# A change to a kernel

A Trainium2 kernel in raw Bass. Each change is traced through the code before it is run; then its result is given, and at the end why.

## The inputs

The reference program's inputs, by name, type and shape:

~~~text
x: float32 [4, 512, 512]
ctx_1024: float32 [4, 512, 256]
L0_attn_weight_qkv: float32 [768, 512]
L0_attn_weight_proj: float32 [512, 512]
L0_xattn_in_proj_w: float32 [512, 256]
L0_xattn_conv_w: float32 [512, 4]
L0_xattn_conv_b: float32 [512]
L0_xattn_x_proj_w: float32 [48, 512]
L0_xattn_dt_proj_w: float32 [512, 16]
L0_xattn_dt_proj_b: float32 [512]
L0_xattn_A_log: float32 [512, 16]
L0_xattn_D: float32 [512]
L0_ffn_lut: float32 [16]
L0_ffn_gate_idx: int32 [1376, 512]
L0_ffn_up_idx: int32 [1376, 512]
L0_ffn_down_idx: int32 [512, 1376]
~~~

## The kernel

This version passes the check below. Parts that the changes do not touch are left out, as marked.

~~~python
import concourse.bass as bass
from concourse import mybir
from contextlib import ExitStack
S, L, H = 4, 512, 512
QT, HD = 4, 32
DM, DI, DS, DR, TAPS = 256, 512, 16, 16, 4
P = 128
LQ = L // S
ET = DI // P
HT = H // P
CR = 4
DR_RING = 6
ST_RING = 6
F = 1376
FT = -(-F // P)
FLAST = F - (FT - 1) * P
EPS = 1e-5
MASKED = -1e30
def decoder_kernel(nc, xT, x, ctxT, wqkvT, wpT, ipT, chan, xpT, dtT, lut, idx, ident_c, headsum_c, spread_c,
                   pick_c, out):
    f32, bf16, i32 = mybir.dt.float32, mybir.dt.bfloat16, mybir.dt.int32
    ALU, ACT, AX = mybir.AluOpType, mybir.ActivationFunctionType, mybir.AxisListType
    x1_scratch = nc.dram_tensor("x1_scratch", [S, L, H], f32, kind="Internal").ap()
    y_scratch = nc.dram_tensor("y_scratch", [S, DI, L], f32, kind="Internal").ap()
    c_scratch = nc.dram_tensor("c_scratch", [S, DS, L], f32, kind="Internal").ap()
    x2_scratch = nc.dram_tensor("x2_scratch", [S, L, H], f32, kind="Internal").ap()
    wd_scratch = nc.dram_tensor("wd_scratch", [FT, P, H], f32, kind="Internal").ap()
    top = ExitStack()
    with top:
        def sem(name, ctx=top):
            return ctx.enter_context(nc.semaphore(name))
        ident = top.enter_context(nc.sbuf_tensor("ident", [P, P], f32))
        banks = top.enter_context(nc.psum_tensor("banks", [P, 8, 512], f32))
        stats = top.enter_context(nc.sbuf_tensor("stats", [P, 4, 6], f32))
        meanvar = top.enter_context(nc.sbuf_tensor("meanvar", [P, 4, 2], f32))
        vareps = top.enter_context(nc.sbuf_tensor("vareps", [P, 4], f32))
        rstd = top.enter_context(nc.sbuf_tensor("rstd", [P, 4], f32))
        shift = top.enter_context(nc.sbuf_tensor("shift", [P, 4], f32))
        minus_half = top.enter_context(nc.sbuf_tensor("minus_half", [P, 4], f32))
        stage1(nc, top, ident, banks, (stats, meanvar, vareps, rstd, shift, minus_half), xT, x, ctxT, wqkvT, wpT,
               ipT, chan, xpT, dtT, ident_c, x1_scratch, y_scratch, c_scratch)
        stage234(nc, top, ident, banks, (stats, meanvar, vareps, rstd, shift, minus_half), lut, idx,
                 x1_scratch, y_scratch, x2_scratch, wd_scratch, out)
def stage1(nc, top, ident, banks, ln, xT, x, ctxT, wqkvT, wpT, ipT, chan, xpT, dtT, ident_c, x1_scratch,
           y_scratch, c_scratch):
    f32 = mybir.dt.float32
    ALU, ACT, AX = mybir.AluOpType, mybir.ActivationFunctionType, mybir.AxisListType
    stats, meanvar, vareps, rstd, shift, minus_half = ln
    ctx = ExitStack()
    with ctx:
        def sb(name, shape, dt=f32):
            return ctx.enter_context(nc.sbuf_tensor(name, shape, dt))
        def sem(name):
            return ctx.enter_context(nc.semaphore(name))
        NH = 4 * QT
        wqkv = sb("wqkv", [P, HT, 6 * P])
        wp = sb("wp", [P, QT, H])
        ip = sb("ip", [P, DM // P, DI])
        ch = sb("ch", [P, ET, TAPS + 3 + DS])
        xp_w = sb("xp_w", [P, ET, 3 * DS])
        dt_w = sb("dt_w", [DR, DI])
        negA = sb("negA", [P, ET, DS])
        ctx_sb = sb("ctx_sb", [P, DM // P, L])
        xT_sb = sb("xT_sb", [P, HT, S, LQ])
        x_sb = sb("x_sb", [P, S, H])
        q = sb("q", [P, S, H])
        kv = sb("kv", [P, S, 2 * P])
        prod_a = sb("prod_a", [P, 4, H])
        prod_b = sb("prod_b", [P, 3, H])
        score = sb("score", [P, S, S, NH])
        prob = sb("prob", [P, S, S, NH])
        rowmax = sb("rowmax", [P, S, NH])
        rowsum = sb("rowsum", [P, S, NH])
        rowinv = sb("rowinv", [P, S, NH])
        attT = sb("attT", [P, S, QT, LQ])
        conv_in = sb("conv_in", [P, ET, TAPS - 1 + L])
        conv_acc = sb("conv_acc", [P, ET, L])
        expneg = sb("expneg", [P, ET, L])
        u = sb("u", [P, 2, ET, L])
        delta = sb("delta", [P, 2, ET, L])
        bc_rows = sb("bc_rows", [2 * DS, L])
        dt_lo = sb("dt_lo", [DR, L])
        BT = sb("BT", [P, 2, S, DS])
        duT = sb("duT", [P, S, DI])
        scaled = sb("scaled", [P, 2, S, DI])
        crep = sb("crep", [P, CR, L])
        decay = sb("decay", [P, DR_RING, L])
        state = sb("state", [P, ST_RING, L])
        relu = conv_in[:, :, TAPS - 1:]
        du = expneg
        conv_w = lambda et, j: ch[:, et, j:j + 1]
        conv_b = lambda et: ch[:, et, TAPS:TAPS + 1]
        dt_b = lambda et: ch[:, et, TAPS + 1:TAPS + 2]
        skip_d = lambda et: ch[:, et, TAPS + 2:TAPS + 3]
        a_log = ch[:, :, TAPS + 3:TAPS + 3 + DS]
        (ip_in, ch_in, wqkv_in, w_in, ctx_in, xT_in, x_in, negA_ready, setup_done, half_ready, inproj_out, xp_ready,
         conv_tap, u_ready, xproj_out, bc_ready, bt_out, bt_ready, delta_out, abs_ready, expneg_ready, relu_ready,
         onep_ready, ln_ready, corr_ready, base_ready, delta_ready, du_ready, duT_out, duT_ready, scaled_ready,
         decay_ready, dbu_out, scan_ready, hc_ready, nsum_done, y_ready, kv_out, kv_ready, q_out, q_ready, prod_ready,
         score_ready, max_ready, sub_ready, exp_ready, sum_ready, inv_ready, prob_ready, pv_step, att_out, attT_ready,
         proj_out, res_ready, stat_ready, mv_ready, ve_ready, rstd_ready, shift_ready, x1_ready, c_stored, x1_out,
         y_out) = [sem(n) for n in (
             "ip_in ch_in wqkv_in w_in ctx_in xT_in x_in negA_ready setup_done half_ready inproj_out xp_ready "
             "conv_tap u_ready xproj_out bc_ready bt_out bt_ready delta_out abs_ready expneg_ready relu_ready "
             "onep_ready ln_ready corr_ready base_ready delta_ready du_ready duT_out duT_ready scaled_ready "
             "decay_ready dbu_out scan_ready hc_ready nsum_done y_ready kv_out kv_ready q_out q_ready prod_ready "
             "score_ready max_ready sub_ready exp_ready sum_ready inv_ready prob_ready pv_step att_out attT_ready "
             "proj_out res_ready stat_ready mv_ready ve_ready rstd_ready shift_ready x1_ready c_stored x1_out "
             "y_out").split()]
        crep_in = [sem(f"crep_in{r}") for r in range(CR)]
        UN = DS * ET
        UNITS = S * UN
        LAG = 4
        N_W = 4
        DOWN = (3, 2, 1, 0)
        nth = lambda s: S - 1 - s
        PV = ([(3, j) for j in range(4)] + [(3, "half"), (3, "sum")] + [(2, j) for j in range(3)]
              + [(2, "half"), (2, "sum")] + [(1, 0), (1, 1), (1, "sum"), (0, 0)])
        PV_DONE = {3: PV.index((3, "sum")) + 1, 2: PV.index((2, "sum")) + 1, 1: PV.index((1, "sum")) + 1,
                   0: len(PV)}
        N_PV = len(PV)
        CONV = [(0, 0), (0, 1), (1, 0), (1, 1), (0, 2), (2, 0), (0, 3), (2, 1), (1, 2), (3, 0), (1, 3), (3, 1), (2, 2),
                (2, 3), (3, 2), (3, 3)]
        conv_count = lambda j, et: CONV.index((j, et)) + 1
        RAMP_JOBS = ([("in", 0, et) for et in range(ET)] + [("kv", 0, s) for s in range(S)] + [("q", 0, 3)]
                     + [("xp", 0, 0), ("bt", 0, 0)] + [("dt", 0, et) for et in range(ET)]
                     + [("q", 0, 2), ("q", 0, 1), ("q", 0, 0)] + [("duT", 0, lc) for lc in range(S)])
        EARLY_ATT = {(2, 0): 3, (2, 2): 2, (3, 0): 1, (3, 2): 0}
        JOBS_AT = {(0, 1): ("in", 0), (0, 3): ("in", 1), (1, 1): ("in", 2), (1, 3): ("in", 3),
# ... lines 130 to 133 left out
                   (10, 1): ("proj", 3), (11, 1): ("proj", 2), (12, 1): ("proj", 1), (13, 1): ("proj", 0),
                   (13, 3): ("duT", 0), (14, 0): ("duT", 1), (14, 1): ("duT", 2), (14, 2): ("duT", 3),
                   (15, 0): ("att", 3), (15, 1): ("att", 2), (15, 2): ("att", 1), (15, 3): ("att", 0)}
        def jobs_of(b, n, et):
            out = []
            if b == 0 and (n, et) in EARLY_ATT:
                out.append(("att", 0, EARLY_ATT[n, et]))
            if (n, et) in JOBS_AT:
                kind, i = JOBS_AT[n, et]
                if kind == "proj":
                    out.append((kind, b, i))
                elif b + 1 < S:
                    out.append((kind, b + 1, i))
            return out
        ORDERED = RAMP_JOBS + [job for b in range(S) for n in range(DS) for et in range(ET) for job in jobs_of(b, n, et)]
        bank_of = lambda job: 2 + ORDERED.index(job) % 2
        with nc.Block() as block:
            @block.sync
            def _(sp):
                def load_ctx(m):
                    if m:
                        sp.wait_ge(inproj_out, ET * m)
                    sp.dma_start(ctx_sb[:], ctxT.rearrange("(t p) (b l) -> p t b l", p=P, b=S)[:, :, m, :])\
                        .then_inc(ctx_in, 16)
                def load_xT(c):
                    if c:
                        sp.wait_ge(q_out, S * c)
                        sp.wait_ge(kv_out, S * c)
                    for t in range(HT):
                        source = xT.rearrange("(t p) (s c l) -> t p s c l", p=P, s=S, c=S)[t, :, :, c, :]
                        sp.dma_start(xT_sb[:, t], source).then_inc(xT_in, 16)
                def load_x(c):
                    if c:
                        sp.wait_ge(x1_out, 16 * c)
                    sp.dma_start(x_sb[:], x.rearrange("s (c p) h -> p s c h", p=P)[:, :, c, :]).then_inc(x_in, 16)
                def store_c(m):
                    sp.wait_ge(bc_ready, 2 * m + 1)
                    sp.dma_start(c_scratch[m], bc_rows[DS:2 * DS, :]).then_inc(c_stored, 16)
                def repeat_c(g):
                    m, n = divmod(g, DS)
                    if n == 0:
                        sp.wait_ge(c_stored, 16 * (m + 1))
                    if g >= CR:
                        sp.wait_ge(hc_ready, ET * (g - CR) + ET)
                    sp.dma_start(crep[:, g % CR, :], c_scratch[m, n:n + 1, :].to_broadcast([P, L]))\
                        .then_inc(crep_in[g % CR], 16)
                def store_x1(c):
                    sp.wait_ge(x1_ready, S * c + S)
                    sp.dma_start(x1_scratch.rearrange("s (c p) h -> p s c h", p=P)[:, :, c, :], x_sb[:])\
                        .then_inc(x1_out, 16)
                def store_y(m):
                    sp.wait_ge(y_ready, ET * m + ET)
                    sp.dma_start(y_scratch.rearrange("b (t p) l -> p b t l", p=P)[:, m], u[:, m % 2])\
                        .then_inc(y_out, 16)
# ... lines 188 to 195 left out
                for b in range(S):
                    for n in range(DS):
                        g = DS * b + n + CR - 1
                        if n == 0:
                            if b == 0:
                                load_xT(1)
                            else:
                                store_x1(b - 1)
                        if n == 1 and b:
                            load_x(b)
                            store_y(b - 1)
                        if n == 3 and b + 2 < S:
                            load_ctx(b + 2)
                        if n == 6 and b + 1 < S:
                            store_c(b + 1)
                        if n == 11 and b + 2 < S:
                            load_xT(b + 2)
                        if g < DS * S:
# ... lines 214 to 217 left out
                sp.wait_ge(y_out, 16 * S)
            @block.tensor
            def _(pe):
                mm = nc.tensor.matmul
                def wait_for_bank(job):
                    at = ORDERED.index(job)
# ... lines 224 to 236 left out
                    elif kind == "dt":
                        pe.wait_ge(relu_ready, ET * m + i + 1)
                    elif kind == "duT":
                        pe.wait_ge(duT_ready, S * m + i + 1)
                    elif kind == "att":
                        pe.wait_ge(attT_ready, S * m + nth(i) + 1)
                    else:
                        pe.wait_ge(res_ready, S * m + nth(i) + 1)
                def in_proj(m, et, bank):
                    if et == 0:
                        pe.wait_ge(ctx_in, 16 * m + 16)
                    for t in range(DM // P):
                        last = mm(banks[:, bank, :], ip[:, t, et * P:(et + 1) * P], ctx_sb[:, t, :],
                                  start=t == 0, stop=t == DM // P - 1)
                    last.then_inc(inproj_out, 1)
                def project_kv(c, s, bank):
                    if s == 0:
                        pe.wait_ge(xT_in, 64 * c + 64)
                        pe.wait_ge(wqkv_in, 16)
                    for t in range(HT):
                        last = mm(banks[:, bank, 0:2 * P], xT_sb[:, t, s, :], wqkv[:, t, QT * P:6 * P],
                                  start=t == 0, stop=t == HT - 1)
                    last.then_inc(kv_out, 1)
                def project_q(c, s, bank):
                    for t in range(HT):
                        last = mm(banks[:, bank, :], xT_sb[:, t, s, :], wqkv[:, t, 0:QT * P],
                                  start=t == 0, stop=t == HT - 1)
                    last.then_inc(q_out, 1)
                def x_proj(m, bank):
                    pe.wait_ge(w_in, 16 * N_W)
                    pe.wait_ge(u_ready, ET * m + ET)
                    for et in range(ET):
                        last = mm(banks[0:3 * DS, bank, :], xp_w[:, et, :], u[:, m % 2, et, :],
                                  start=et == 0, stop=et == ET - 1)
                    last.then_inc(xproj_out, 1)
                def b_transposed(m, bank):
                    pe.wait_ge(bc_ready, 2 * m + 1)
                    for lc in range(S):
                        last = nc.tensor.transpose(banks[:, bank, lc * DS:(lc + 1) * DS],
                                                   bc_rows[0:DS, lc * LQ:(lc + 1) * LQ], ident[0:DS, 0:DS])
                    last.then_inc(bt_out, 1)
                def delta_mm(m, et, bank):
                    pe.wait_ge(bc_ready, 2 * m + 2)
                    mm(banks[:, bank, :], dt_w[:, et * P:(et + 1) * P], dt_lo[:], start=True, stop=True)\
                        .then_inc(delta_out, 1)
                def du_transposed(m, lc, bank):
                    pe.wait_ge(du_ready, ET * m + ET)
                    for et in range(ET):
                        last = nc.tensor.transpose(banks[:, bank, et * P:(et + 1) * P],
                                                   du[:, et, lc * LQ:(lc + 1) * LQ], ident[:])
                    last.then_inc(duT_out, 1)
                def attention_transposed(c, s, bank):
                    pe.wait_ge(pv_step, N_PV * c + PV_DONE[s])
                    for t in range(QT):
                        last = nc.tensor.transpose(banks[:, bank, t * LQ:(t + 1) * LQ], q[:, s, t * P:(t + 1) * P],
                                                   ident[:])
                    last.then_inc(att_out, 1)
                def project(c, s, bank):
                    pe.wait_ge(attT_ready, S * c + nth(s) + 1)
                    for t in range(QT):
                        last = mm(banks[:, bank, :], attT[:, s, t, :], wp[:, t, :], start=t == 0, stop=t == QT - 1)
                    last.then_inc(proj_out, 1)
                def do_job(job):
                    kind, m, i = job
                    wait_for_bank(job)
                    bank = bank_of(job)
                    if kind == "in":
                        in_proj(m, i, bank)
                    elif kind == "kv":
                        project_kv(m, i, bank)
                    elif kind == "q":
                        project_q(m, i, bank)
                    elif kind == "xp":
                        x_proj(m, bank)
                    elif kind == "bt":
                        b_transposed(m, bank)
                    elif kind == "dt":
                        delta_mm(m, i, bank)
                    elif kind == "duT":
                        du_transposed(m, i, bank)
                    elif kind == "att":
                        attention_transposed(m, i, bank)
                    else:
                        project(m, i, bank)
                def input_transposed(k):
                    g, et = divmod(k, ET)
                    if et == 0:
                        pe.wait_ge(scaled_ready, S * g + S)
                    if k >= 2:
                        pe.wait_ge(scan_ready, k - 1)
                    for lc in range(S):
                        last = nc.tensor.transpose(banks[:, k % 2, lc * LQ:(lc + 1) * LQ],
                                                   scaled[:, g % 2, lc, et * P:(et + 1) * P], ident[:])
                    last.then_inc(dbu_out, 1)
                def add_to_sum(k):
                    b, n, et = k // UN, k // ET % DS, k % ET
                    if n == 0 and b:
                        pe.wait_ge(y_ready, ET * (b - 1) + et + 1)
                    pe.wait_ge(hc_ready, k + 1)
                    mm(banks[:, 4 + et, :], ident[:], state[:, k % ST_RING, :], start=n == 0, stop=n == DS - 1)\
                        .then_inc(nsum_done, 1)
                pe.wait_ge(ip_in, 16)
                for job in RAMP_JOBS:
                    do_job(job)
                for k in range(UNITS):
                    input_transposed(k)
                    for job in jobs_of(k // UN, k // ET % DS, k % ET):
                        do_job(job)
                    if k >= LAG:
                        add_to_sum(k - LAG)
                for k in range(UNITS - LAG, UNITS):
                    add_to_sum(k)
            @block.scalar
            def _(act):
                A = nc.scalar.activation
                act.dma_start(ch[:], chan).then_inc(ch_in, 16)
                act.dma_start(wqkv[:], wqkvT.rearrange("(t p) n -> p t n", p=P)).then_inc(wqkv_in, 16)
                act.dma_start(xp_w[:], xpT.rearrange("(t p) n -> p t n", p=P)).then_inc(w_in, 16)
                act.dma_start(dt_w[:], dtT).then_inc(w_in, 16)
                act.dma_start(ident[:], ident_c).then_inc(w_in, 16)
                act.dma_start(wp[:], wpT.rearrange("(t p) n -> p t n", p=P)).then_inc(w_in, 16)
                act.wait_ge(ch_in, 16)
                A(negA[:], a_log, ACT.Exp).then_inc(negA_ready, 1)
                def keep_in(m, et):
                    if et == 0 and m:
                        act.wait_ge(delta_ready, ET * m)
                    act.wait_ge(inproj_out, ET * m + et + 1)
                    A(conv_in[:, et, TAPS - 1:], banks[:, bank_of(("in", m, et)), :], ACT.Copy).then_inc(xp_ready, 1)
                def keep_kv(c, s):
                    if s == 0 and c:
                        act.wait_ge(pv_step, N_PV * c)
                    act.wait_ge(kv_out, S * c + s + 1)
                    A(kv[:, s, :], banks[:, bank_of(("kv", c, s)), 0:2 * P], ACT.Copy).then_inc(kv_ready, 1)
                def keep_q(c, s):
                    if s == S - 1 and c:
                        act.wait_ge(att_out, S * c)
                    act.wait_ge(q_out, S * c + nth(s) + 1)
                    A(q[:, s, :], banks[:, bank_of(("q", c, s)), :], ACT.Copy).then_inc(q_ready, 1)
                def silu_u(m):
                    if m >= 2:
                        act.wait_ge(y_out, 16 * (m - 1))
                    for et in range(ET):
                        act.wait_ge(conv_tap, 16 * m + conv_count(TAPS - 1, et))
                        A(u[:, m % 2, et, :], conv_acc[:, et, :], ACT.Silu).then_inc(u_ready, 1)
                def keep_bc(m):
                    bank = bank_of(("xp", m, 0))
                    if m:
                        act.wait_ge(c_stored, 16 * m)
                        act.wait_ge(bt_out, m)
                    act.wait_ge(xproj_out, m + 1)
                    A(bc_rows[:], banks[0:2 * DS, bank, :], ACT.Copy).then_inc(bc_ready, 1)
                    A(dt_lo[:], banks[2 * DS:3 * DS, bank, :], ACT.Copy).then_inc(bc_ready, 1)
                def keep_bt(m):
                    act.wait_ge(bt_out, m + 1)
                    A(BT[:, m % 2].rearrange("p c n -> p (c n)"), banks[:, bank_of(("bt", m, 0)), 0:S * DS], ACT.Copy)\
                        .then_inc(bt_ready, 1)
                def absolute(m, et):
                    if et == 0 and m:
                        act.wait_ge(duT_out, S * m)
                    act.wait_ge(delta_out, ET * m + et + 1)
                    A(expneg[:, et, :], banks[:, bank_of(("dt", m, et)), :], ACT.Abs, bias=dt_b(et))\
                        .then_inc(abs_ready, 1)
                def exp_negative(m):
                    act.wait_ge(abs_ready, ET * m + ET)
                    A(expneg[:], expneg[:], ACT.Exp, scale=-1.0).then_inc(expneg_ready, 1)
                def log_onep(m):
                    act.wait_ge(onep_ready, m + 1)
                    A(delta[:, m % 2], conv_acc[:], ACT.Ln).then_inc(ln_ready, 1)
                def keep_duT(m, lc):
                    if lc == 0 and m:
                        act.wait_ge(scaled_ready, S * DS * m)
                    act.wait_ge(duT_out, S * m + lc + 1)
                    A(duT[:, lc, :], banks[:, bank_of(("duT", m, lc)), :], ACT.Copy).then_inc(duT_ready, 1)
                def exp_scores(c):
                    act.wait_ge(sub_ready, c + 1)
                    A(prob[:], prob[:], ACT.Exp, scale=float(HD) ** -0.5).then_inc(exp_ready, 1)
                def keep_attT(c, s):
                    if s == S - 1 and c:
                        act.wait_ge(proj_out, S * c)
                    act.wait_ge(att_out, S * c + nth(s) + 1)
                    A(attT[:, s].rearrange("p t l -> p (t l)"), banks[:, bank_of(("att", c, s)), :], ACT.Copy)\
                        .then_inc(attT_ready, 1)
                def scale_input(g):
                    m, n = divmod(g, DS)
                    if n == 0:
                        act.wait_ge(duT_ready, S * m + S)
                        act.wait_ge(bt_ready, m + 1)
                    if g >= 2:
                        act.wait_ge(dbu_out, ET * (g - 2) + ET)
                    for lc in range(S):
                        A(scaled[:, g % 2, lc, :], duT[:, lc, :], ACT.Copy, scale=BT[:, m % 2, lc, n:n + 1])\
                            .then_inc(scaled_ready, 1)
                def decays(g):
                    m, n = divmod(g, DS)
                    for et in range(ET):
                        k = ET * g + et
                        if n == 0:
                            act.wait_ge(delta_ready, ET * m + et + 1)
                        if k >= DR_RING:
                            act.wait_ge(scan_ready, k - DR_RING + 1)
                        A(decay[:, k % DR_RING, :], delta[:, m % 2, et, :], ACT.Exp, scale=negA[:, et, n:n + 1])\
                            .then_inc(decay_ready, 1)
                for et in range(ET):
                    keep_in(0, et)
                keep_kv(0, 0)
                keep_kv(0, 1)
                silu_u(0)
                keep_kv(0, 2)
                keep_kv(0, 3)
                keep_q(0, 3)
                keep_bc(0)
                keep_bt(0)
                for et in range(ET):
                    absolute(0, et)
                exp_negative(0)
                keep_q(0, 2)
                keep_q(0, 1)
                log_onep(0)
                keep_q(0, 0)
                act.wait_ge(setup_done, 3)
                for et in range(S):
# ... lines 458 to 461 left out
                for b in range(S):
                    more = b + 1 < S
                    m = c = b + 1
                    for n in range(DS):
                        if more:
# ... lines 467 to 485 left out
                            elif n == 8:
                                log_onep(m)
                        if b and n == 0:
                            for s in DOWN[1:]:
                                keep_attT(b, s)
                        g = DS * b + n + 1
                        if g < DS * S and n < DS - 1:
                            scale_input(g)
                        if more:
                            if n == 6:
                                absolute(m, 0)
                            elif n == 14:
                                keep_duT(m, 0)
                                keep_duT(m, 1)
                        if g < DS * S and n < DS - 1:
                            decays(g)
                        if more:
# ... lines 503 to 536 left out
            def _(dve):
                V = nc.vector
                def conv(m, i):
                    j, et = CONV[i]
                    tap = conv_in[:, et, j:j + L]
                    if j == 0:
                        if et == 0 and m:
                            dve.wait_ge(ln_ready, m)
                        dve.wait_ge(xp_ready, ET * m + et + 1)
# ... lines 546 to 551 left out
                def positive(m, et):
                    dve.wait_ge(abs_ready, ET * m + et + 1)
                    V.tensor_scalar(relu[:, et, :], banks[:, bank_of(("dt", m, et)), :], dt_b(et), 0.0, ALU.add,
                                    ALU.max).then_inc(relu_ready, 1)
                def one_plus(m):
                    dve.wait_ge(expneg_ready, m + 1)
                    V.tensor_scalar(conv_acc[:], expneg[:], 1.0, None, ALU.add).then_inc(onep_ready, 1)
                def correction(m):
                    dve.wait_ge(onep_ready, m + 1)
                    V.scalar_tensor_tensor(expneg[:], conv_acc[:], -1.0, expneg[:], ALU.add, ALU.subtract)\
                        .then_inc(corr_ready, 1)
                def softplus_base(m):
                    dve.wait_ge(corr_ready, m + 1)
                    dve.wait_ge(relu_ready, ET * m + ET)
                    V.tensor_tensor(relu, relu, expneg[:], ALU.subtract).then_inc(base_ready, 1)
                def softplus(m, et):
                    dve.wait_ge(base_ready, m + 1)
                    dve.wait_ge(ln_ready, m + 1)
                    V.tensor_tensor(delta[:, m % 2, et, :], delta[:, m % 2, et, :], relu[:, et, :], ALU.add)\
                        .then_inc(delta_ready, 1)
                def delta_u(m, et):
                    dve.wait_ge(delta_ready, ET * m + et + 1)
                    V.tensor_tensor(du[:, et, :], delta[:, m % 2, et, :], u[:, m % 2, et, :], ALU.mult)\
                        .then_inc(du_ready, 1)
                def head_sums(c, i):
                    buf = prod_a if i in (3, 1) else prod_b
                    dve.wait_ge(prod_ready, S * c + nth(i) + 1)
                    V.tensor_reduce(score[:, i, 0:i + 1, :], buf[:, 0:i + 1, :].rearrange("p j (h d) -> p j h d", d=HD),
                                    AX.X, ALU.add).then_inc(score_ready, 1)
                def softmax_difference(c):
                    dve.wait_ge(score_ready, S * c + S)
                    V.tensor_reduce(rowmax[:], score[:].rearrange("p i j h -> p i h j"), AX.X, ALU.max)\
                        .then_inc(max_ready, 1)
                    dve.wait_ge(max_ready, c + 1)
                    V.tensor_tensor(prob[:], score[:], rowmax[:].unsqueeze(2).to_broadcast([P, S, S, NH]),
                                    ALU.subtract).then_inc(sub_ready, 1)
                def softmax_quotient(c):
                    dve.wait_ge(exp_ready, c + 1)
                    V.tensor_reduce(rowsum[:], prob[:].rearrange("p i j h -> p i h j"), AX.X, ALU.add)\
                        .then_inc(sum_ready, 1)
                    dve.wait_ge(sum_ready, c + 1)
                    V.reciprocal(rowinv[:], rowsum[:]).then_inc(inv_ready, 1)
                    dve.wait_ge(inv_ready, c + 1)
                    V.tensor_tensor(prob[:], prob[:], rowinv[:].unsqueeze(2).to_broadcast([P, S, S, NH]), ALU.mult)\
                        .then_inc(prob_ready, 1)
                def residual(c, s):
                    dve.wait_ge(proj_out, S * c + nth(s) + 1)
                    if s == S - 1:
                        dve.wait_ge(x_in, 16 * c + 16)
                    V.tensor_tensor(x_sb[:, s, :], banks[:, bank_of(("proj", c, s)), :], x_sb[:, s, :], ALU.add)\
                        .then_inc(res_ready, 1)
                    dve.wait_ge(res_ready, S * c + nth(s) + 1)
                    V.bn_stats(stats[:, s, :], x_sb[:, s, :]).then_inc(stat_ready, 1)
                    dve.wait_ge(stat_ready, S * c + nth(s) + 1)
                    V.bn_aggr(meanvar[:, s, :], stats[:, s, :]).then_inc(mv_ready, 1)
                def variance(c):
                    dve.wait_ge(mv_ready, S * c + S)
                    V.tensor_scalar(vareps[:], meanvar[:, :, 1], EPS, None, ALU.add).then_inc(ve_ready, 1)
                def mean_shift(c):
                    dve.wait_ge(rstd_ready, c + 1)
                    V.scalar_tensor_tensor(shift[:], meanvar[:, :, 0], -1.0, rstd[:], ALU.mult, ALU.mult)\
                        .then_inc(shift_ready, 1)
                def normalized(c, s):
                    dve.wait_ge(shift_ready, c + 1)
                    V.tensor_scalar(x_sb[:, s, :], x_sb[:, s, :], rstd[:, s:s + 1], shift[:, s:s + 1],
                                    ALU.mult, ALU.add).then_inc(x1_ready, 1)
                def scan(k):
                    dve.wait_ge(dbu_out, k + 1)
                    dve.wait_ge(decay_ready, k + 1)
                    if k >= ST_RING:
                        dve.wait_ge(nsum_done, k - ST_RING + 1)
                    V.tensor_tensor_scan(state[:, k % ST_RING, :], decay[:, k % DR_RING, :], banks[:, k % 2, :], 0.0,
                                         ALU.mult, ALU.add).then_inc(scan_ready, 1)
                def skip_add(b, et):
                    dve.wait_ge(nsum_done, UN * b + UN - ET + et + 1)
                    V.scalar_tensor_tensor(u[:, b % 2, et, :], u[:, b % 2, et, :], skip_d(et), banks[:, 4 + et, :],
                                           ALU.mult, ALU.add).then_inc(y_ready, 1)
# ... lines 629 to 650 left out
                for b in range(S):
                    more = b + 1 < S
                    m = c = b + 1
                    for n in range(DS):
                        for et in range(ET):
                            at = (n, et)
                            scan(UN * b + ET * n + et)
                            if b == 0 and at == (0, 0):
                                softmax_quotient(0)
                            if b:
# ... lines 661 to 730 left out
            def _(pool):
                G = nc.gpsimd
                def head_products(c, i):
                    buf = prod_a if i in (3, 1) else prod_b
                    if i == S - 1:
                        pool.wait_ge(kv_ready, S * c + S)
                    if i < 2:
                        pool.wait_ge(score_ready, S * c + nth(i + 2) + 1)
                    pool.wait_ge(q_ready, S * c + nth(i) + 1)
                    shape = [P, i + 1, QT, P]
                    G.tensor_tensor(buf[:, 0:i + 1, :].rearrange("p j (t d) -> p j t d", d=P),
                                    q[:, i, :].rearrange("p (t d) -> p t d", d=P).unsqueeze(1).to_broadcast(shape),
                                    kv[:, 0:i + 1, 0:P].unsqueeze(2).to_broadcast(shape), ALU.mult)\
                        .then_inc(prod_ready, 1)
                def weighted_values(c, at):
# ... lines 746 to 749 left out
                    if what in ("half", "sum"):
                        pool.wait_ge(pv_step, N_PV * c + at)
                    if i == 3 and what == "half":
                        G.tensor_tensor(buf[:, 0:2, :], buf[:, 0:2, :], buf[:, 2:4, :], ALU.add).then_inc(pv_step, 1)
                    elif what == "half":
# ... lines 755 to 768 left out
                def output_product(k):
                    g, et = divmod(k, ET)
                    if et == 0:
                        pool.wait_ge(crep_in[g % CR], 16 * (g // CR) + 16)
                    pool.wait_ge(scan_ready, k + 1)
                    G.tensor_tensor(state[:, k % ST_RING, :], state[:, k % ST_RING, :], crep[:, g % CR, :], ALU.mult)\
                        .then_inc(hc_ready, 1)
                def inverse_root(c):
                    pool.wait_ge(ve_ready, c + 1)
                    if c:
                        pool.wait_ge(x1_ready, S * c)
                    G.tensor_tensor(rstd[:], vareps[:], minus_half[:], ALU.pow).then_inc(rstd_ready, 1)
# ... lines 781 to 784 left out
                for b in range(S):
                    more = b + 1 < S
                    c = b + 1
                    for n in range(DS):
                        for et in range(ET):
                            at = (n, et)
                            output_product(UN * b + ET * n + et)
                            if b == 0 and 1 <= ET * n + et:
                                for at_pv in range(2 * (ET * n + et) - 2, min(2 * (ET * n + et), N_PV)):
                                    weighted_values(0, at_pv)
# ... lines 795 to 807 left out
def stage234(nc, top, ident, banks, ln, lut, idx, x1_scratch, y_scratch, x2_scratch, wd_scratch, out):
    f32, f32r, i32 = mybir.dt.float32, mybir.dt.float32r, mybir.dt.int32
    ALU, ACT, AX = mybir.AluOpType, mybir.ActivationFunctionType, mybir.AxisListType
    stats, meanvar, vareps, rstd, shift, minus_half = ln
    ctx = ExitStack()
    with ctx:
        def sb(name, shape, dt=f32):
            return ctx.enter_context(nc.sbuf_tensor(name, shape, dt))
        def sem(name):
            return ctx.enter_context(nc.semaphore(name))
# ... lines 818 to 835 left out
        WD, HG, HTILE = FT * H, 512, FT * P
# ... lines 837 to 860 left out
        TT = S * L // P
        GT = 4
        TB = S * L // 512
        RR = 4
        LEAF_ROLE = [0, 1, 2, 3, 1, 3, 2, 4]
        MUX = [(0, 1, 1), (2, 3, 1), (0, 2, 2), (1, 3, 1), (2, 4, 1), (1, 2, 2), (0, 1, 3)]
        MUX_LEAVES = [2, 4, 4, 6, 7, 7, 7]
        MUX_AFTER = {2: 2, 5: 5, 6: 6}
        LEAF_AFTER = {4: 1, 5: 2, 6: 3}
        LEAF_AFTER_LAST = {1: 5, 2: 4, 3: 6}
        ROLES = [(None, 0, 1, 3, 2), (None, 2, 3, 1, 0)]
        def buffer(role, c, parity):
            return leaf[:, ROLES[parity][role], :] if role else w32[:, c, :]
        def X2T_BANK(b, ht):
            return (6 + ht) % 8 if b < 3 else 6 + ht % 2
        ORDER = [("split", 4), ("split", 5), ("norm", 0), ("norm", 1), ("split", 6), ("norm", 2), ("norm", 3),
# ... lines 877 to 880 left out
        with nc.Block() as block:
            @block.sync
            def _(sp):
                def load_idx(f, c):
                    sp.dma_start(idx_sb[:, c, :], idx[f, :, c * H:(c + 1) * H]).then_inc(idx_in[c], 16)
                def next_idx(f, c):
                    sp.wait_ge(mux_ready, f * 21 + 7 * c + 7)
                    load_idx(f + 1, c)
                def store_x2(b):
                    sp.wait_ge(x2_ready, b * 4 + 4)
                    sp.dma_start(x2_scratch[b].rearrange("(t p) h -> p t h", p=P), x1b[b]).then_inc(x2_out, 16)
                def store_wd(f):
                    sp.wait_ge(mux_ready, f * 21 + 21)
                    sp.dma_start(wd_scratch[f], w32[:, 2, :]).then_inc(wd_stored, 16)
# ... lines 895 to 932 left out
                sp.wait_ge(stored, TT * 16)
            @block.tensor
            def _(pe):
                mm = nc.tensor.matmul
                def residual(b):
                    pe.wait_ge(x1_in[b], 16)
                    for lt in range(4):
                        if b:
                            pe.wait_ge(x2_ready, (b - 1) * 4 + lt + 1)
                        mm(banks[:, 2 + lt, :], ident[:], x1b[b][:, lt, :], start=True, stop=False)
                        if lt == 0:
                            pe.wait_ge(gated, b + 1)
                        for et in range(4):
                            last = mm(banks[:, 2 + lt, et * P:(et + 1) * P], yb[b][:, et, lt * P:(lt + 1) * P],
                                      ident[:], start=False, stop=et == 3)
                        last.then_inc(sum_out, 1)
                def x2_over(b):
                    pe.wait_ge(x2_ready, b * 4 + 4)
                    for ht in range(4):
                        if b:
                            pe.wait_ge(x2lo_ready, b * 4 + ht - (1 if b == 3 and ht >= 2 else 3))
                        for lt in range(4):
                            last = nc.tensor.transpose(banks[:, X2T_BANK(b, ht), lt * P:(lt + 1) * P],
                                                       x1b[b][:, lt, ht * P:(ht + 1) * P], ident[:])
                        last.then_inc(x2T_out, 1)
# ... lines 958 to 985 left out
                def down(bank, f, hi, lo):
                    rows = P if f < FT - 1 else FLAST
                    for n, (h, w) in enumerate(((hi, wd[0]), (hi, wd[1]), (lo, wd[0]))):
                        last = mm(banks[:, bank, :], h[0:rows], w[0:rows, f, :],
                                  start=f == 0 and n == 0, stop=f == FT - 1 and n == 2)
                    return last
# ... lines 992 to 1001 left out
                def four_tiles(t0, first=False):
                    for d in range(4):
                        pe.wait_ge(hlo_ready, t0 + d - GT + 1)
                        if not first:
                            pe.wait_ge(res_ready, t0 + d - 3)
                        for f in range(FT):
                            last = down(4 + d, f, h_hi[d % 2][:, f, :], h_lo[d % 2][:, f, :])
                        last.then_inc(down_out, 1)
# ... lines 1010 to 1013 left out
            def _(act):
                A = nc.scalar.activation
                def gates(b):
                    act.wait_ge(x1_in[b], 16)
                    if b >= 2:
                        act.wait_ge(gated, b - 1)
                    A(gate[b % 2], x1b[b], ACT.Silu).then_inc(gate_ready, 1)
                def norm_apply(b):
                    act.wait_ge(shift_ready, b + 1)
                    for lt in range(4):
                        A(x1b[b][:, lt, :], banks[:, 2 + lt, :], ACT.Identity, bias=shift[:, lt:lt + 1],
                          scale=rstd[:, lt:lt + 1]).then_inc(x2_ready, 1)
                def x2T_hi(b):
                    for ht in range(HT):
                        act.wait_ge(x2T_out, b * 4 + ht + 1)
                        A(x2T[:, 0, ht, b * 512:(b + 1) * 512], banks[:, X2T_BANK(b, ht), :], ACT.Copy)\
                            .then_inc(x2hi_ready, 1)
                def leaves(f, c, par, js=range(7), first=False):
# ... lines 1032 to 1034 left out
                    for j in js:
# ... lines 1036 to 1045 left out
                        A(buffer(LEAF_ROLE[j], c, parity), bit0[:, parity, :], ACT.Identity,
                          bias=table[:, 2 * j:2 * j + 1], scale=table_gap[:, j:j + 1]).then_inc(leaf_ready, 1)
                        if j == 3 and c:
                            act.wait_ge(mux_ready, n7)
                            if not first and not isinstance(f, int) or isinstance(f, int) and f >= 2:
                                act.wait_ge(gate_up_out, f * 4 - 4)
                            A(wgu[:, par, c - 1, 0, :], w32[:, c - 1, :], ACT.Copy).then_inc(whi_ready, 1)
                def silus(f, tb):
                    act.wait_ge(gate_up_out, f * 4 + tb + 1)
                    if not isinstance(f, int) or f or tb >= 2:
                        act.wait_ge(h_ready, f * 4 + tb - 1)
                    A(silu[:, tb % 2, :], banks[:, 2 * tb, :], ACT.Silu).then_inc(silu_ready, 1)
# ... lines 1058 to 1074 left out
                def tile(f, par):
                    for c in range(3):
                        leaves(f + 1, c, par)
                        silus(f, c)
                    silus(f, 3)
# ... lines 1080 to 1087 left out
                for f in range(FT):
                    act.wait_ge(wd_in[f % 3], 16 * (f // 3 + 1))
                    A(wd[0][:, f, :], w32[:, f % 3, :], ACT.Copy).then_inc(wdhi_ready, 1)
                    if f >= 2:
                        act.wait_ge(group_step, f - 1)
                    A(hg[f % 2][0], hT[:, f, 0:GT * P], ACT.Copy).then_inc(hghi_ready, 1)
                for what, t in ORDER:
                    if what == "split":
                        if t >= GT + 2:
                            act.wait_ge(down_out, t - 1)
                        A(h_hi[t % 2], hT[:, :, t * P:(t + 1) * P], ACT.Copy).then_inc(hhi_ready, 1)
                    else:
                        act.wait_ge(shift4_ready, t + 1)
                        A(res[:, t % RR, :], res[:, t % RR, :], ACT.Identity, bias=shift[:, t % 4:t % 4 + 1],
                          scale=rstd[:, t % 4:t % 4 + 1]).then_inc(out_ready, 1)
            @block.vector
            def _(dve):
                V = nc.vector
                def take_bit(k, f, c, parity):
                    if k == 0:
                        dve.wait_ge(idx_in[c], f * 16 + 16)
                    else:
                        if not (isinstance(f, int) and f == 0 and c == 0):
                            dve.wait_ge(mux_ready, f * 21 + 7 * c - 7 + 4 + k)
                    dst = bits[:, k - 1, :] if k else bit0[:, parity, :]
                    V.tensor_scalar(dst, idx_sb[:, c, :], 1 << k, None, ALU.bitwise_and).then_inc(bits_ready, 1)
# ... lines 1114 to 1131 left out
                def norm_factors(b):
                    for lt in range(4):
                        dve.wait_ge(sum_out, b * 4 + lt + 1)
                        V.bn_stats(stats[:, lt, :], banks[:, 2 + lt, :]).then_inc(stat_ready, 1)
                    for lt in range(4):
                        dve.wait_ge(stat_ready, b * 4 + lt + 1)
                        V.bn_aggr(meanvar[:, lt, :], stats[:, lt, :]).then_inc(mv_ready, 1)
                    dve.wait_ge(mv_ready, b * 4 + 4)
                    V.tensor_scalar(vareps[:], meanvar[:, :, 1], EPS, None, ALU.add).then_inc(ve_ready, 1)
                    dve.wait_ge(rstd_ready, b + 1)
                    V.scalar_tensor_tensor(shift[:], meanvar[:, :, 0], -1.0, rstd[:], ALU.mult, ALU.mult)\
                        .then_inc(shift_ready, 1)
                def x2T_lo(b):
                    for ht in range(HT):
                        dve.wait_ge(x2hi_ready, b * 4 + ht + 1)
                        V.tensor_tensor(x2T[:, 1, ht, b * 512:(b + 1) * 512], banks[:, X2T_BANK(b, ht), :],
                                        x2T[:, 0, ht, b * 512:(b + 1) * 512].bitcast(f32), ALU.subtract)\
                            .then_inc(x2lo_ready, 1)
# ... lines 1150 to 1161 left out
                def inner(f, tb):
                    dve.wait_ge(silu_ready, f * 4 + tb + 1)
                    V.tensor_tensor(hT[:, f, tb * 512:(tb + 1) * 512], silu[:, tb % 2, :],
                                    banks[:, 2 * tb + 1, :], ALU.mult).then_inc(h_ready, 1)
                def tile(f, par, last=False):
                    for c in range(3):
                        select(f + 1, c, par, last=last and c == 2)
                        inner(f, c)
                    inner(f, 3)
# ... lines 1171 to 1208 left out
            def _(pool):
                G = nc.gpsimd
                def stage2_rstd(b):
                    pool.wait_ge(ve_ready, b + 1)
                    if b:
                        pool.wait_ge(x2_ready, 4 * b)
                    G.tensor_tensor(rstd[:], vareps[:], minus_half[:], ALU.pow).then_inc(rstd_ready, 1)
                def gate_y(b):
                    pool.wait_ge(gate_ready, b + 1)
                    pool.wait_ge(y_in[b], 16)
                    G.tensor_tensor(yb[b], yb[b], gate[b % 2], ALU.mult).then_inc(gated, 1)
                def top_and_leaf7(f, c, par):
                    parity = (par + c) % 2
                    pool.wait_ge(idx_in[c], f * 16 + 16)
                    if not (isinstance(f, int) and f == 0 and c == 0):
                        pool.wait_ge(mux_ready, f * 21 + 7 * c)
                    G.tensor_tensor(pool_wait_here[:, 0:1], minus_half[:, 0:1], minus_half[:, 0:1], ALU.add)
                    G.tensor_scalar(bits[:, 2, :], idx_sb[:, c, :], 8, None, ALU.is_ge).then_inc(top_ready, 1)
                    pool.wait_ge(bits_ready, f * 9 + 3 * c + 1)
                    G.tensor_tensor(pool_wait_here[:, 1:2], minus_half[:, 0:1], minus_half[:, 0:1], ALU.add)
                    G.tensor_scalar(buffer(4, c, parity), bit0[:, parity, :], table_gap[:, 7:8], table[:, 14:15],
                                    ALU.mult, ALU.add).then_inc(leaf7_ready, 1)
                def low_part(f, c, par):
                    if c:
                        pool.wait_ge(whi_ready, f * 2 + c)
                        G.tensor_tensor(wgu[:, par, c - 1, 1, :], w32[:, c - 1, :],
                                        wgu[:, par, c - 1, 0, :].bitcast(f32), ALU.subtract).then_inc(wlo_ready, 1)
# ... lines 1236 to 1249 left out
                def tile(f, par):
                    for c in range(3):
                        top_and_leaf7(f, c, par)
                        low_part(f, c, par)
# ... lines 1254 to 1265 left out
def kernel(**inputs):
# ... lines 1267 to 1270 left out
    def arr(name):
        return np.asarray(inputs[name])
# ... lines 1273 to 1279 left out
    def tiles(w):
        return np.concatenate([w, w[:FT * P - F]], axis=0).reshape(FT, P, H)
# ... lines 1282 to 1292 left out
    pick = np.tile(np.eye(32), (3, 1)).astype(ml_dtypes.bfloat16)
# ... lines 1294 to 1312 left out
    for name, a in arrays.items():
        a = arrays[name] = np.ascontiguousarray(a)
        args[name] = nc.dram_tensor(f"in_{name}", a.shape, mybir.dt.from_np(a.dtype), kind="ExternalInput").ap()
    out = nc.dram_tensor("out_0", (S, L, H), mybir.dt.float32, kind="ExternalOutput").ap()
# ... lines 1317 to 1320 left out
~~~

## The check

Each version is built for the chip and then run in the instruction-level simulator with its race detector on. The run must end, and the outputs must be finite and agree with the reference within bounds. A version can fail by a data race, a semaphore race, a deadlock, NaN or inf, wrong values, a read of memory that it has not written, or a refusal by the build. The simulator fills memory that was never written with NaN and refuses most reads of bytes that still belong to an earlier tile. The race detector takes semaphore waits and drains, with what follows from them, as order. Queue order serves between TensorE's matmuls and transposes, except in the row-tile case below; on another engine it does not order a compute instruction's write after an earlier compute instruction's read, whatever the distance. It also counts as data races, when nothing orders them, two engines on one PSUM bank and 32-partition quadrant, reads included; two matmuls from different row tiles of one tiling mode into one bank and quadrant; and two Pool instructions in which different Q7 cores both read or both write the same 16 partitions, the cores being counted from each operand's start partition. A wait on an engine's compute instruction covers its earlier compute instructions. Most reads of SBUF or PSUM bytes last written under another tensor's name are refused, padding included.

## Change 1, to the kernel above

~~~diff
--- before.py
+++ after.py
@@ -81,8 +81,8 @@
         bc_rows = sb("bc_rows", [2 * DS, L])
         dt_lo = sb("dt_lo", [DR, L])
         BT = sb("BT", [P, 2, S, DS])
-        duT = sb("duT", [P, S, DI])
-        scaled = sb("scaled", [P, 2, S, DI])
+        duT = sb("duT", [P, 2, S, DI])
+        diag_b = sb("diag_b", [P, 2, S, LQ])
         crep = sb("crep", [P, CR, L])
         decay = sb("decay", [P, DR_RING, L])
         state = sb("state", [P, ST_RING, L])
@@ -325,8 +325,8 @@
                     if k >= 2:
                         pe.wait_ge(scan_ready, k - 1)
                     for lc in range(S):
-                        last = nc.tensor.transpose(banks[:, k % 2, lc * LQ:(lc + 1) * LQ],
-                                                   scaled[:, g % 2, lc, et * P:(et + 1) * P], ident[:])
+                        last = mm(banks[:, k % 2, lc * LQ:(lc + 1) * LQ], duT[:, g // DS % 2, lc, et * P:(et + 1) * P],
+                                  diag_b[:, g % 2, lc, :], start=True, stop=True)
                     last.then_inc(dbu_out, 1)
                 def add_to_sum(k):
                     b, n, et = k // UN, k // ET % DS, k % ET
@@ -403,10 +403,10 @@
                     act.wait_ge(onep_ready, m + 1)
                     A(delta[:, m % 2], conv_acc[:], ACT.Ln).then_inc(ln_ready, 1)
                 def keep_duT(m, lc):
-                    if lc == 0 and m:
-                        act.wait_ge(scaled_ready, S * DS * m)
+                    if lc == 0 and m >= 2:
+                        act.wait_ge(dbu_out, UN * (m - 1))
                     act.wait_ge(duT_out, S * m + lc + 1)
-                    A(duT[:, lc, :], banks[:, bank_of(("duT", m, lc)), :], ACT.Copy).then_inc(duT_ready, 1)
+                    A(duT[:, m % 2, lc, :], banks[:, bank_of(("duT", m, lc)), :], ACT.Copy).then_inc(duT_ready, 1)
                 def exp_scores(c):
                     act.wait_ge(sub_ready, c + 1)
                     A(prob[:], prob[:], ACT.Exp, scale=float(HD) ** -0.5).then_inc(exp_ready, 1)
@@ -424,7 +424,7 @@
                     if g >= 2:
                         act.wait_ge(dbu_out, ET * (g - 2) + ET)
                     for lc in range(S):
-                        A(scaled[:, g % 2, lc, :], duT[:, lc, :], ACT.Copy, scale=BT[:, m % 2, lc, n:n + 1])\
+                        A(diag_b[:, g % 2, lc, :], ident[:], ACT.Copy, scale=BT[:, m % 2, lc, n:n + 1])\
                             .then_inc(scaled_ready, 1)
                 def decays(g):
                     m, n = divmod(g, DS)
~~~

### Trace

1. Hunks in diff order.
 - Allocation: `duT` goes from [P, S, DI] to [P, 2, S, DI]. `scaled` [P, 2, S, DI] goes away and `diag_b` [P, 2, S, LQ] appears.
 - `input_transposed`: four transposes of `scaled` become four `mm` with `duT[:, g // DS % 2, lc, ...]` stationary and `diag_b[:, g % 2, lc, :]` moving, into bank `k % 2`.
 - `keep_duT`: it writes slot `m % 2`. Its wait `scaled_ready, S * DS * m` becomes `dbu_out, UN * (m - 1)` for m >= 2.
 - `scale_input`: it writes `diag_b` from `ident` instead of `scaled` from `duT`. Its waits and increments are unchanged.

2. Space and names. Old bytes per partition were 8192 (`duT`) plus 16384 (`scaled`), or 24576. The new ones are 16384 plus 2·4·128·4 = 4096, or 20480, so stage 1 shrinks by 4 KiB. In the printed code `scaled` is used only in the lines that change; `mm` is bound at the top of the tensor block, ahead of the call.

3. Arithmetic. `scale_input` computes `ident[p, l] * BT[p, m % 2, lc, n]`, so `diag_b` holds B[p] where l = p and 0 elsewhere. A matmul gives lhsT.T @ rhs, so out[d, l] = sum over p of duT[p, d]·diag[p, l] = duT[l, d]·B[l]. The old transpose of `duT * B` gave the same element at [d, l]. Each sum has one nonzero term, and zero times a finite value adds 0. All 128 rows of `duT` are written by `keep_duT` from 512 columns, so no unwritten row can bring NaN into the contraction.

4. Operand legality. lhsT is [128, 128] fp32 in SBUF, rhs is [128, 128] fp32 in SBUF, and the output is [128, 128] fp32 at columns lc·128 of one bank. The four outputs together fill the 512 columns. On ACT, the input is [128, 128], the output [128, 128], and the scale a [P, 1] pointer, as an ACTIVATE allows.

5. Does `start=True` four times in one bank destroy earlier quarters? The Trainium skill's PSUM page says that the first matmul's flag clears bits over the bank × quadrants, not the data; bytes not written stay readable. Each quarter is a complete one-matmul group with no later accumulation, so the cleared bits are never consulted. The quarters lc = 0..2 survive the clear at lc = 3.

6. PSUM bank reuse. `if k >= 2: pe.wait_ge(scan_ready, k - 1)` stands. For k = 2 it needs scan_ready 1, so scan(0) has left bank 0; for k = 255 it needs 254, so scan(253) has left bank 1. The scan waits `dbu_out, k + 1`, incremented by the last matmul of the unit; matmuls complete in program order, so all four are covered.

7. `diag_b`, write to read. PE waits `scaled_ready, S * g + S` at et 0. For g = 0 that is 4, for g = 17 it is 72, for g = 63 it is 256, each the count after the four writes of that g. Units with et 1..3 come later on the same engine, behind that wait.

8. `diag_b`, read to overwrite. `if g >= 2: act.wait_ge(dbu_out, ET * (g - 2) + ET)`. For g = 2 it needs 4: units 0..3, all the readers of slot 0, are complete. For g = 33 it needs 128, so units through 127 (g = 31) are done. At g = 63 it needs 248, so g = 61 is done. The same wait also covers write after write, since those units waited for the older writes.

9. `duT`, write to read by PE. This is a moved read: PE previously did not read `duT`. Does PE wait for it? Its wait for this in `input_transposed` is on `scaled_ready`. For n = 0 of block m, `scale_input` waits `duT_ready, S * m + S` on ACT before its four increments. Block 0: duT_ready 4, then scaled_ready 4. Block 2: duT_ready 12, then scaled_ready 132. PE's wait on 132 therefore follows from all four `keep_duT(2, lc)`. Slot choice agrees: g // DS % 2 for g = 32..47 is 0, and `keep_duT(2, ...)` writes slot 0.

10. `duT`, read to overwrite. Slot 0 is rewritten by `keep_duT(2, 0)`, which waits dbu_out 64·1 = 64. Block 0 holds units 0..63, so all readers of slot 0 have finished. `keep_duT(3, 0)` waits 128, units 64..127 of slot 1. For m = 1, slot 1 has no earlier user, so absence of a wait exposes nothing. Only lc = 0 waits; would lc = 1..3 be uncovered? They follow on the same ACT queue after that wait, at n = 14 for lc 1, with lc 2 and 3 among the omitted lines 503 to 536. That they follow lc 0 is what the increasing `duT_ready` count requires.

11. Does `keep_duT(m)` now disturb a block still being read? At n = 14 of b = 1, g reaches 31, and PE may still be reading slot 1 for block 1. `keep_duT(2, 0)` writes slot 0. With the old single buffer this overlap would have been a race; two slots separate it.

12. Can the new wait block for ever? `keep_duT(2, 0)` comes after `scale_input(31)` in ACT order, and that call already waited dbu_out 4·29 + 4 = 120. A wait for 64 is then already met. For m = 3, `scale_input(47)` waited 184, above 128. No cycle can be added by it.

13. The removed wait `scaled_ready, S * DS * m` made ACT wait for its own reads of `duT` and `BT`. Is anything else left leaning on it? `keep_bt(m)` overwrites BT slot m % 2, last read for block m - 2. PE issues the bt(m) job in block m - 1, as `out.append((kind, b + 1, i))` shows, after waiting `scaled_ready` for the last g of block m - 2. For m = 2 that is scaled_ready 64. `keep_bt` waits `bt_out, m + 1`, so the order passes through PE. For m = 1 no earlier reader of slot 1 exists. The reads of `BT` are still ACT's own, with `bt_ready` waited at n = 0.

14. `delta` could have used the removed wait as well: `log_onep(m)` rewrites slot m % 2, read by `decays` in block m - 2. It waits `onep_ready` from DVE, whose scans waited `decay_ready` for those units. That order never passed through `keep_duT`.

15. New ACT read of `ident`. The DMA `act.dma_start(ident[:], ident_c).then_inc(w_in, 16)` is issued from the ACT queue, which gives no completion order. ACT shows no wait on `w_in`. Is the first read in `scale_input(0)` ordered? PE's `x_proj(0)` does `pe.wait_ge(w_in, 16 * N_W)`, 64, the full sum of the four DMAs. It then increments `xproj_out`, and ACT's `keep_bc(0)` waits `xproj_out, m + 1` = 1. `scale_input(0)` also waits `bt_ready` 1 and `duT_ready` 4, both after that point. So the identity has landed before ACT reads it, and the whole [P, P] tile is written under that name. No printed line in stage 1 writes `ident` again.

16. Left-out lines (458 to 461, 503 to 536) hold the ramp and the block-end calls of `scale_input` and `keep_duT`. The waits inside those functions carry the order with the calls in the sequence they had, and the diff moves no call.

17. Weighing. No race, stall, wrong slot or illegal operand was found. The riskiest new access is ACT's read of `ident`, closed by `act.wait_ge(xproj_out, m + 1)` behind PE's `pe.wait_ge(w_in, 16 * N_W)`. The next riskiest is the rewrite of `duT`, closed by `act.wait_ge(dbu_out, UN * (m - 1))`. The forecast is that the version passes.

Verdict before the run: it passes the check (chance of passing: 91 in 100).

### Result

The version passed the check. It also gave the right result on a Trainium2 chip.

## Why change 1 passed

A near version failed with a data race:

~~~text
RaceCondition: Single-core race (core 0)
WRITE(duT) without proper synchronization with prior op READ(duT) which is PE instruction #433, but this WRITE is only synchronized with PE instructions through #431.
Prior Instruction I-880 :  PE Matmult wait:S[scan_ready]>=55 out=[dt.float32@banks_set:[[4096, 128], [1, 128]]] in=[dt.float32@diag_b_set:[[1024, 128], [1, 128]], dt.float32@duT_set:[[2048, 128], [1, 128]]] start_tensor_calc=True stop_tensor_calc=True tile_size=(128, 128) tile_position=(0, 0) 
[cut]
~~~

From that version to this one:

~~~diff
--- before.py
+++ after.py
@@ -82,5 +82,5 @@
         dt_lo = sb("dt_lo", [DR, L])
         BT = sb("BT", [P, 2, S, DS])
-        duT = sb("duT", [P, S, DI])
+        duT = sb("duT", [P, 2, S, DI])
         diag_b = sb("diag_b", [P, 2, S, LQ])
         crep = sb("crep", [P, CR, L])
@@ -326,5 +326,5 @@
                         pe.wait_ge(scan_ready, k - 1)
                     for lc in range(S):
-                        last = mm(banks[:, k % 2, lc * LQ:(lc + 1) * LQ], duT[:, lc, et * P:(et + 1) * P],
+                        last = mm(banks[:, k % 2, lc * LQ:(lc + 1) * LQ], duT[:, g // DS % 2, lc, et * P:(et + 1) * P],
                                   diag_b[:, g % 2, lc, :], start=True, stop=True)
                     last.then_inc(dbu_out, 1)
@@ -404,8 +404,8 @@
                     A(delta[:, m % 2], conv_acc[:], ACT.Ln).then_inc(ln_ready, 1)
                 def keep_duT(m, lc):
-                    if lc == 0 and m:
-                        act.wait_ge(scaled_ready, S * DS * m)
+                    if lc == 0 and m >= 2:
+                        act.wait_ge(dbu_out, UN * (m - 1))
                     act.wait_ge(duT_out, S * m + lc + 1)
-                    A(duT[:, lc, :], banks[:, bank_of(("duT", m, lc)), :], ACT.Copy).then_inc(duT_ready, 1)
+                    A(duT[:, m % 2, lc, :], banks[:, bank_of(("duT", m, lc)), :], ACT.Copy).then_inc(duT_ready, 1)
                 def exp_scores(c):
                     act.wait_ge(sub_ready, c + 1)
~~~

The riskiest spot is rewriting `duT`, which the tensor engine now reads directly through all 64 units of a block. `keep_duT(2, 0)` waits `dbu_out, UN * (m - 1)` = 64, so every reader of slot 0 has finished; `keep_duT(3, 0)` waits 128. For m = 1, slot 1 has had no reader.

The near version had one slot and waited `scaled_ready, S * DS * m`. For m = 1 that is 64, a count which ACT itself raises in `scale_input(15)`; it says nothing of matmul reads. The other waits reach `dbu_out` 56 and `duT_out` 5, the latter from the job at `(13, 3): ("duT", 0)` behind unit 55. The blamed read, PE #433, carries `scan_ready>=55`, so it belongs to unit k = 56. The write is synchronized only through #431. The message does not name the writer; `keep_duT(1, 0)` is likely.

Before the change, ACT alone read `duT`, so `scaled_ready` was the completion count of its readers. The deciding rule, that a write needs semaphore order after an earlier engine's read, comes from the check and the message. Moving the wait alone to `dbu_out`, without the second slot: not run. The near version on a chip: not run. The passing version was right on a chip.

The trace in hindsight. Step 10 decided it: 64 and 128 on `dbu_out` cover all units of the slot's previous block, and step 11 names the single-buffer race that the near version shows. Step 9 closes the new read by `duT_ready` through `scaled_ready`, 12 and 132 for block 2; step 15 closes the new read of `ident`. Recounting the values in steps 2, 6 to 10, 12, 13 and 15 gives the same numbers. Steps 10 and 16 rested on left-out lines for the places of lc 2 and 3 and the block-end calls, and step 13 partly for the place of the bt jobs; the pass settles those for the simulator.

To carry over. When a matmul starts to read a buffer that formerly only another engine read, check that the wait before each overwrite counts the matmul's completions, and that a second slot covers writes made while the block is still being read.
